# A change to a kernel

A Trainium2 kernel in raw Bass. Each change is traced through the code before it is run; then its result is given, and at the end why.

## The inputs

From the reference program:

~~~python
kernel_name = 'mk_decoder_preln_d2_seqx_r8_a91ad9'
~~~

The reference program's inputs, by name, type and shape:

~~~text
x: float32 [4, 256, 256]
itok_BxS_13_99985: int32 [4, 256]
ctx_2048: float32 [4, 256, 256]
L0_attn_Wq: float32 [256, 256]
L0_attn_bq: float32 [256]
L0_attn_Wk: float32 [64, 256]
L0_attn_bk: float32 [64]
L0_attn_Wv: float32 [64, 256]
L0_attn_bv: float32 [64]
L0_attn_Wo: float32 [256, 256]
L0_attn_bo: float32 [256]
L0_ffn_gate_w: float32 [8, 256]
L0_ffn_w1: float32 [8, 256, 352]
L0_ffn_w2: float32 [8, 176, 256]
L0_ffn_sw1: float32 [176, 256]
L0_ffn_sw2: float32 [176, 256]
L0_ffn_sw3: float32 [256, 176]
L1_attn_in_proj_w: float32 [2112, 256]
L1_attn_conv1d_weight: float32 [1536, 1, 4]
L1_attn_conv1d_bias: float32 [1536]
L1_attn_z_bias: float32 [512]
L1_attn_D: float32 [64]
L1_attn_out_proj_w: float32 [256, 512]
L1_ffn_gate_weight: float32 [8, 256]
L1_ffn_gate_up_weights: float32 [8, 352, 256]
L1_ffn_down_weights: float32 [8, 256, 176]
L1_ffn_shared_gate_up: float32 [704, 256]
L1_ffn_shared_down: float32 [256, 352]
~~~

## The kernel

This version passes the check below. Parts that the changes do not touch are left out, as marked.

~~~python
from contextlib import ExitStack
import numpy as np
import concourse.bass as bass
from concourse import mybir
ALU = mybir.AluOpType
ACT = mybir.ActivationFunctionType
AX = mybir.AxisListType
F32 = mybir.dt.float32
F32R = mybir.dt.float32r
BF16 = mybir.dt.bfloat16
I32 = mybir.dt.int32
U32 = mybir.dt.uint32
P = 128
B, L, D = 4, 256, 256
TOK = B * L
NT = L // P
KD = D // P
EPS = 1e-5
NH, HD = 16, 16
NKV = 4
QSCALE = HD ** -0.5
NEG = -1e30
SLOTS = 6
KQ = SLOTS * HD
VW = 32
VOCAB, E0 = 12500, 4
DVE_EXPERTS = 3
PER_EXPERT = VOCAB // E0
NE, FE = 8, 176
HALF = TOK // 2
TH = HALF // P
GU = 2 * FE
FH = FE // 2
WU = KD * GU + 2 * D
NBK = (2 * HALF + NE * (P - 1)) // P
SHARED = {"C": 1, "F": 2}
FIRST_EXPERT = {"C": 0, "F": 2}
FIRST_SHARED = {"C": NE, "F": 0}
UNITS = {s: NE + n for s, n in SHARED.items()}
SPLITS = {"C": (8, 4, 5, 6, 7, 0, 1, 2, 3), "F": (2, 3, 4, 5, 6, 7, 8, 9, 0, 1)}
SPLIT_EARLY = {"C": 5, "F": 8}
EARLY = KD * (384 + D) + E0 * KD * D + E0 * TOK // 2
AUX = 384 + D + NT * 320
WMOE = 3840
DI, NS, NG, NV = 512, 64, 8, 64
PV = DI // NV
CONV = DI + 2 * NG * NS
CT = CONV // P
KS = 4
NB = 12
HG = 4
NHG = NV // HG
PAIRS = CT // 2
BESIDE_C = 8
FIRST_PAIRS = 8
FIRST_SPLITS = (8, 11)
LATER_SPLITS = (4, 8)
REST = 1
SECOND_SPLITS = (6, 10)
LAG = 5
MUL_LAG = 2
UNIT_SLOTS = ((0, "cb", 0), (3, "state", 0), (3, "at", 1), (6, "y_t", -1), (7, "dz", 1), (8, "dz2", 1), (9, "dy_t", -1),
# ... lines 63 to 66 left out
COMB_SLOTS = (2, 3, 5, 6)
LATER_TURNS = (6, 9)
SECOND_STEPS = ((21, "dt_in"), (22, "dtc"), (23, "dt_p1"), (24, "dt_a1"), (25, "dt_p2"), (26, "dt_a2"), (27, "dt_p3"), (28, "dt_a3"),
                (29, "dt_sum"), (33, "acum"), (34, "acumc"), (37, "last"), (38, "lastc"), (39, "dec_in"), (40, "dec_exp"),
                (41, "ap_hi"), (42, "ap_mid"), (43, "ap_lo"), (44, "ddt"))
BESIDE_C_STEPS = ((4, "dt_in"), (4, "dtc"), (4, "dt_p1"), (5, "dt_a1"), (5, "dt_p2"), (5, "dt_a2"), (6, "dt_p3"), (6, "dt_a3"),
                  (6, "dt_sum"), (7, "acum"), (7, "acumc"), (8, "last"), (8, "lastc"), (8, "dec_in"), (9, "dec_exp"),
                  (9, "ap_hi"), (9, "ap_mid"), (10, "ap_lo"), (10, "ddt"))
PAIR_SLOTS = (((1, "din"), (2, "din2"), (3, "ev"), (5, 1), (6, 2), (8, 3), (9, "th"), (10, "silu")),
              ((4, "din"), (5, "din2"), (6, "ev"), (9, 1), (10, 2), (11, 3), (12, "th"), (13, "silu")),
              ((10, "din"), (11, "din2"), (12, "ev"), (13, 1), (14, 2), (15, 3), (16, "th"), (18, "silu")))
RR = 3 + 3 * HG
GH = NHG // 2
RA = HG * 3 * GH
LOADS_IN_E = {(0, 2): (0,), (0, 6): (1, 2), (0, 10): (3,), (1, 2): (4,), (1, 6): (5, 6), (1, 10): (7,), (2, 2): (8,), (2, 6): (9,)}
SPLITS_IN_E = {(0, 8): (0,), (1, 0): (1,), (1, 4): (2,), (1, 8): (3,), (2, 0): (4,), (2, 4): (5,), (2, 8): (6,), (3, 1): (7,)}
def blocks(s):
    routed = [[("r", hf, j) for j in range(NBK)] for hf in range(2)]
    shared = [[("sh", t, n) for t in range(4 * hf, 4 * hf + 4) for n in range(SHARED[s])] for hf in range(2)]
    order = shared[0] + routed[0] + routed[1] + shared[1] if s == "C" else routed[0] + routed[1] + shared[0] + shared[1]
    return [(s, *b) for b in order]
def schedule(stages):
    steps = []
    after = {s: stages[i + 1] if i + 1 < len(stages) else None for i, s in enumerate(stages)}
    def norm(s, b):
        if after[s] is not None:
            steps.append(("ln", after[s], b))
    def turn(s, b):
        if s is not None and s != "E":
            steps.append(("lt", s, b))
    for b in range(B):
        steps.append(("ln", stages[0], b))
        turn(stages[0], b)
    late, last_norm = [], []
    beside_c = BESIDE_C if "D" in stages and stages[stages.index("D") - 1:stages.index("D")] == "C" else 0
    if stages[0] == "B":
        steps.append(("tokens", "B", 0))
    def din(m):
        steps.extend((kind, "D", divmod(m, PAIRS)) for kind in ("din", "din2", "ev"))
    def taps(m):
        steps.extend(("tap", "D", (*divmod(m, PAIRS), k)) for k in range(1, KS))
    def silu(m):
        steps.append(("th", "D", divmod(m, PAIRS)))
        steps.append(("silu", "D", divmod(m, PAIRS)))
    for s in stages:
        steps.append(("switch", s, 0))
        nxt = after[s]
        if s in "AE":
# ... lines 115 to 132 left out
            for b in range(B):
                for k in range(NB):
# ... lines 135 to 146 left out
                        steps.append(("o_t", s, b - 1))
                    if k == 3 and b:
                        steps.append(("o", s, b - 1))
                        if s == "A" or b < 3:
                            norm(s, b - 1)
                    if k == 2 and b == 0 and nxt == "B":
                        steps.append(("tokens", "B", 0))
                    if k == 6:
                        steps.append(("y_t", s, (b, 0)))
                    if k == 5 and s == "E" and b == 3:
                        norm(s, b - 1)
                    if k == (7 if s == "E" and b < 3 else 9) and b:
                        turn(nxt, b - 1)
                    if s == "E" and nxt == "F":
                        steps.extend(("wload", nxt, i) for i in LOADS_IN_E.get((b, k), ()))
                        steps.extend(("wsplit", nxt, i) for i in SPLITS_IN_E.get((b, k), ()))
                        if (b, k) == (2, 8):
                            steps.append(("gate", nxt, 0))
                        if (b, k) == (2, 10):
                            steps.extend((("rank", nxt, 0), ("route", nxt, 0), ("send", nxt, 0)))
                if b + 1 < B:
                    steps.append(("m_t", s, b + 1))
                steps.append(("y_t", s, (b, 1)))
                if b + 2 < B:
                    steps.append(("stack_t", s, b + 2))
            steps.append(("o_t", s, B - 1))
            steps.append(("o", s, B - 1))
            norm(s, B - 1)
            late.append((nxt, B - 1))
        elif s == "B":
            steps.append(("b_mask", s, 0))
            while late:
                turn(*late.pop(0))
            steps.append(("b_mask", s, 1))
            steps.append(("b_h", s, 0))
            steps.append(("b_h", s, 1))
            steps.extend(("wload", nxt, i) for i in range(UNITS["C"]))
            for b in range(B):
                steps.extend(("wsplit", nxt, i) for i in ((0, 1), (2,), (3,), (4,))[b])
                steps.append(("b_y", s, b))
                if b == 2:
                    turn(nxt, 0)
                    turn(nxt, 1)
                    steps.append(("gate", nxt, 0))
                if b == 3:
                    steps.extend((("rank", nxt, 0), ("route", nxt, 0), ("send", nxt, 0)))
                if b < 2:
                    norm(s, b)
            late.extend((nxt, b) for b in (2, 3))
        elif s in "CF":
            bl = blocks(s)
            n = len(bl)
            last_of = {hf: max(q for q, b in enumerate(bl) if b[1] == "r" and b[2] == hf) for hf in range(2)}
            events = {}
            def at_step(q, *what):
                events.setdefault(q, []).extend(what)
            for i in range(SPLIT_EARLY[s], UNITS[s]):
                at_step((i - SPLIT_EARLY[s]) // 2 if s == "C" else 2 + 2 * (i - SPLIT_EARLY[s]), ("wsplit", s, i))
            if s == "C":
                for b in (2, 3):
                    at_step(b + 1, ("ln", s, b))
                    at_step(b + 3, ("lt", s, b))
            else:
                at_step(0, *(("lt", *l) for l in late))
            late = []
            at_step(8 if s == "C" else 2, ("gate", s, 1))
            at_step(11 if s == "C" else 5, ("rank", s, 1), ("route", s, 1), ("send", s, 1))
            for hf in range(2):
                q = last_of[hf] + 4
                held = s == "C" and hf
                if not held:
                    at_step(q, *(("gath", s, (hf, m)) for m in range(8)))
                    for m in range(8):
                        at_step(q + 2 + m // 2, ("comb", s, (hf, m)))
                    if nxt:
                        at_step(q + 3, ("ln", nxt, 2 * hf))
                        at_step(q + 5, ("ln", nxt, 2 * hf + 1))
            if nxt == "D":
                q = last_of[0] + 4
                at_step(4, ("d_init", nxt, 0))
                at_step(q + 5, ("lt", nxt, 0))
                at_step(q + 7, ("lt", nxt, 1))
                for j, kind in BESIDE_C_STEPS:
                    at_step(q + 7 + (j - 4) * 3 // 2, (kind, nxt, 0))
                for m in range(beside_c):
                    j = q + 6 + m if m < 6 else q + 9 + m - 6
                    j = (q + 6, q + 7, q + 8, q + 9, q + 10, q + 11, q + 12, q + 13)[m]
                    at_step(j, *((kind, nxt, divmod(m, PAIRS)) for kind in ("din", "din2", "ev")))
                    at_step(j + 1, *(("tap", nxt, (*divmod(m, PAIRS), k)) for k in range(1, KS)))
                    at_step(j + 2, *((kind, nxt, divmod(m, PAIRS)) for kind in ("th", "silu")))
            steps.extend(("ld", s, q) for q in range(5))
            steps.extend(("bx", s, q) for q in range(2))
# ... lines 239 to 261 left out
            def put(slot, kind, key):
                slots.setdefault(slot, []).append((kind, s, key))
# ... lines 264 to 313 left out
    def fill(ring, *key):
        at[ring][key] = len(at[ring])
# ... lines 316 to 366 left out
def decoder(nc, A, out, stages="ABCDEF"):
    steps = schedule(stages)
    at = number(steps)
    with ExitStack() as ctx:
        def sb(name, shape, dt=F32):
            return ctx.enter_context(nc.sbuf_tensor("s_" + name, shape, dt))
        def ps(name):
            return ctx.enter_context(nc.psum_tensor(name, [P, 512], F32))
        def sem(name):
            return ctx.enter_context(nc.semaphore(name))
        bank = [ps(f"bank{i}") for i in range(8)]
        V = bank[0:2]
        AR = [bank[2], bank[3], bank[6]]
        S = bank[2:4]
        R = bank[6]
        O = bank[4:6]
        T = bank[7]
        G = bank[0:4]
        Y = bank[5:7]
        XB = bank[2]
        HB = bank[3:5]
# ... lines 388 to 400 left out
        ARENA = 26176
        WIN = ARENA + EARLY + AUX + WMOE
        WOUT = WIN + KD * (CONV + DI + NV)
        HI = {"C": ARENA + KD * (384 + D) - 2 * UNITS["C"] * WU, "F": WOUT + DI // P * D - 2 * UNITS["F"] * WU}
        LO = {s_: HI[s_] + UNITS[s_] * WU for s_ in "CF"}
        NR, NYB, NGB = 3, 3, 4
        WORK = {"C": ARENA + EARLY, "F": 0}
        SPLIT_AT = {s_: WORK[s_] + (NGB + NR + NYB) * D for s_ in "CF"}
        def over(name, base, size, dtype=F32R):
            with ExitStack() as lent:
                lent.enter_context(nc.sbuf_tensor("s_below_" + name, [P, base], F32))
                return lent.enter_context(nc.sbuf_tensor("s_" + name, [P, size], dtype))
# ... lines 413 to 456 left out
        def cut(words, dt=F32, parts=P):
            a = arena[0:parts, at_[0]:at_[0] + words]
            at_[0] += words
            assert at_[0] <= ARENA, at_
            return a if dt is F32 else a.bitcast(dt)
        qf = cut(2 * 512).rearrange("p (c n) -> p c n", c=2)
        stk = cut(2 * 32 * KQ // 2, BF16).rearrange("p (c h s d) -> p c h s d", c=2, h=32, s=SLOTS)
        QT = cut(2 * NH * L // 2, BF16).rearrange("p (c h q) -> p c h q", c=2, h=NH)
        KT = cut(2 * NH * L // 2, BF16).rearrange("p (c h q) -> p c h q", c=2, h=NH)
# ... lines 466 to 469 left out
        MT = cut(L // 2, BF16, 2 * NH)
        NPT = 4
        PT = cut(NPT * 512).rearrange("p (c n) -> p c n", c=NPT)
# ... lines 473 to 486 left out
        NRAW = 2
# ... lines 488 to 491 left out
        NU = B * NT
        AT = cut(2 * P // 2, BF16, RA).rearrange("p (i s) -> p i s", i=2)
        nAT = cut(2 * P // 2, BF16, RA).rearrange("p (i s) -> p i s", i=2)
        RS, RZ = NHG * HG * P // 2, NHG * P // 2
        rows_s = cut(RS, BF16, RR).rearrange("p (j g s) -> p j g s", j=HG, g=NHG)
        rows_z = cut(RZ, BF16, RR).rearrange("p (g z) -> p g z", g=NHG)
        XS = NHG * P
# ... lines 499 to 503 left out
        XD = cut(DI)
        Du = cut(2 * DI).rearrange("p (c n) -> p c n", c=2)
        CBs = cut(2 * NG * P).rearrange("p (c g s) -> p c g s", c=2, g=NG)
        NM = 8
        M4 = cut(4 * 512).rearrange("p (c n) -> p c n", c=4)
        M = [M4[:, c, :] if c < 4 else early[:, (c - 4) * 512:(c - 3) * 512] for c in range(NM)]
# ... lines 510 to 513 left out
        HV = NU * NV // 2
# ... lines 515 to 518 left out
        def half_of(i):
            return i // (NU // 2)
        def words(base, n, size):
            return [mega[:, base + size * i:base + size * (i + 1)] for i in range(n)]
        work = {}
        for s_, base in WORK.items():
            g0 = base + NGB * D
            small = ARENA + 1280 if s_ == "C" else base + 5120
            work[s_] = {
                "gathered": words(base, NGB, D), "rows": words(g0, NR, D), "yb": words(g0 + NR * D, NYB, D),
                **{name: [a[:, D * n:D * (n + 1)] for n in range(2)] for name, a in split[s_].items()},
                "sg": words(small, 2, FE), "act": words(small + 2 * FE, 2, FE)}
            assert g0 + 14 * D <= (WIN if s_ == "C" else HI["F"])
        assert 1280 + 4 * FE <= 2048
        def sems(names):
            return [sem(n) for n in names.split()]
        x_in, const_in, attn_in, ctx_in, tok_in, gate_in, mix_in, hot_in = sems(
            "x_in const_in attn_in ctx_in tok_in gate_in mix_in hot_in")
        NWI = 5
        w_in = [sem(f"w_in{i}") for i in range(NWI)]
        wh_ready, wl_pool, wl_dve, ah_ready, al_ready = sems("wh_ready wl_pool wl_dve ah_ready al_ready")
        stored, init, zero_in = sems("stored init zero_in")
        rows_in = [sem(f"rows_in{i}") for i in range(NR)]
        y_out = [sem(f"y_out{i}") for i in range(NYB)]
        g_in = [sem(f"g_in{i}") for i in range(NGB)]
        sent, bx_full, xh_ready, xl_ready, gu_full, sg_ready, act_ready, bat_full, dn_full, yb_ready, x_moved = sems(
            "sent bx_full xh_ready xl_ready gu_full sg_ready act_ready bat_full dn_full yb_ready x_moved")
        hot_ready, pos_ready = sems("hot_ready pos_ready")
        dv, ac, pl = sems("dv ac pl")
# ... lines 548 to 566 left out
        first = {s: i for i, s in enumerate(stages)}
# ... lines 568 to 571 left out
        def ln_index(s, b):
            return first[s] * B + b
        def attn_index(s, b):
            return attns.index(s) * B + b
        def xn_of(s, b):
            if s == "E":
                k = sum(t < s for t in turned) % 2
                return xnT[:, k].rearrange("p k t -> p (k t)").rearrange("p (n d) -> p n d", d=D)[:, NT * b:NT * b + NT, :]
            return xn[:, b % 2]
        def rounded_off(s, b):
            return xn[:, 0].rearrange("p t d -> p (t d)") if (s, b) == ("E", 0) and begun_in_d else r1
        info, routed_n, x_n, y_n = {}, 0, 0, 0
        for s_ in stages:
            if s_ in "CF":
                for q_, blk in enumerate(blocks(s_)):
# ... lines 587 to 589 left out
                    info[s_, q_] = dict(n=len(info), routed=routed, blk=blk, r=routed_n, x=x_n - (not new_x), new_x=new_x,
                                        y=y_n, new_y=new_x, end_y=end_y)
                    routed_n, x_n, y_n = routed_n + routed, x_n + new_x, y_n + end_y
        n_of_x, moves, move_at, last_move = {}, 0, {}, {}
        for key, f in info.items():
            n_of_x[f["x"]] = f["n"]
        for kind, s_, i_ in steps:
            if kind == "yst" and not info[s_, i_]["routed"] and info[s_, i_]["end_y"]:
                moves += 1
                move_at["sh", info[s_, i_]["y"]] = moves
                last_move[s_, info[s_, i_]["blk"][2] // NT] = moves
            if kind == "comb":
                moves += 1
                move_at[s_, i_] = moves
                last_move[s_, 2 * i_[0] + i_[1] // 4] = moves
        by_y = {f["y"]: f for f in info.values() if f["end_y"]}
        routed_in = {s_: sum(f["routed"] for (t_, _), f in info.items() if t_ == s_) for s_ in "CF"}
        gathers = {}
        for kind, s_, i_ in steps:
            if kind == "gath":
                gathers[s_, i_] = len(gathers)
        moves_before = {"C": 0, "F": max([v for k, v in move_at.items() if k[0] == "C"], default=0)}
        splits_before = {"C": 0, "F": UNITS["C"] * ("C" in first)}
        halves_before = {"C": 0, "F": 2 * ("C" in first)}
        early_before = {"C": 0, "F": SPLIT_EARLY["C"] * ("C" in first)}
        blocks_end = {s_: 1 + max([f["n"] for (t_, _), f in info.items() if t_ == s_], default=-1) for s_ in "CF"}
        y_end = {s_: 1 + max([f["y"] for (t_, _), f in info.items() if t_ == s_], default=-1) for s_ in "CF"}
        def xnT_of(s):
            return xnT[:, turned.index(s) % 2]
        def added(s, b):
            if s in "AE":
                return attn_added, attn_index(s, b) + 1
            if s == "B":
                return y_read, at["Y"][s, b] + 1
            if s in "CF":
                return x_moved, last_move[s, b]
            return v_read, at["V"]["dy", s, NT * b + 1] + 1
        def previous(s):
            if s == "D":
                return yb_ready, y_end["C"]
            return added(stages[first[s] - 1], B - 1)
        def before_d(engine):
            if beside_c and first["C"]:
                engine.wait_ge(*previous("C"))
            elif first["D"] and not beside_c:
                engine.wait_ge(*previous("D"))
        out_v = out.rearrange("b (t p) d -> p (b t) d", p=P)
        xd = [nc.dram_tensor(f"xd{hf}", (NBK * P, D), F32).ap() for hf in range(2)]
        yd = [nc.dram_tensor(f"yd{hf}", (NBK * P, D), F32).ap() for hf in range(2)]
        x_v = A["x"].rearrange("b (t p) d -> p (b t) d", p=P)
        ctx_v = A["ctx"].rearrange("b (t p) d -> p (b t) d", p=P)
        def row(name, n):
            return A[name].rearrange("(a n) -> a n", a=1).to_broadcast([P, n])
        block = ctx.enter_context(nc.Block())
        first_moe = next(s_ for s_ in stages if s_ in "CF")
        def y_stored(s, hf, slot):
            last = max(f["y"] for (t_, _), f in info.items() if t_ == s and f["routed"] and f["blk"][2] == hf)
            return sum(1 for y_, f in by_y.items() if y_ <= last and f["routed"] and y_ % NYB == slot)
        def move_of_gather(k):
            return move_at[next(key for key, n_ in gathers.items() if n_ == k)]
        def stage_of(ring, key):
            return key[0] if ring == "Y" else key[1]
        def stack_end(k, t):
            return at["A"]["stack_t", attns[k // B], k % B, t, 2]
        @block.sync
        def _(sp):
# ... lines 656 to 678 left out
            for kind, s, i in steps:
                if kind == "wload":
# ... lines 681 to 685 left out
                    if w >= NWI:
                        sp.wait_ge(wh_ready, w - NWI + 1)
                    sp.dma_start(wraw[s][:, WU * SPLITS[s][i]:WU * (SPLITS[s][i] + 1)], A["w" + s][SPLITS[s][i]]).then_inc(w_in[w % NWI], 16)
                elif kind == "ld":
                    f = info[s, i]
# ... lines 691 to 700 left out
                elif kind == "yst":
# ... lines 702 to 705 left out
                    if s == "F" and j == 0 and hf == 0 and "C" in first:
                        sp.wait_ge(x_moved, moves_before["F"])
                    sp.wait_ge(yb_ready, f["y"] + 1)
                    sp.dma_start(yd[hf][j * P:(j + 1) * P, :], work[s]["yb"][f["y"] % NYB]).then_inc(y_out[f["y"] % NYB], 16)
# ... lines 710 to 741 left out
        def _(pool):
            g = nc.gpsimd
            own = [0]
            def link(ins):
                own[0] += 1
                ins.then_inc(pl, 1)
                pool.wait_ge(pl, own[0])
            link(g.memset(mhalf[:, :], -0.5))
            for kind, s, i in steps:
# ... lines 751 to 754 left out
                elif kind == "switch" and s in "AE":
                    if first[s]:
                        pool.wait_ge(*previous(s))
                    pool.wait_ge(rstd_ready, B * (first[s] + 1) - (s == "E" and "D" in first))
                    if s == "E" and begun_in_d:
                        pool.wait_ge(stack_ready, NT * (attn_index(s, 0) + 1))
# ... lines 761 to 787 left out
                elif kind == "send":
                    if i == 0 and s == first_moe:
                        pool.wait_ge(zero_in, 32)
                    if s == "F" and "C" in first:
                        pool.wait_ge(bx_full, routed_in["C"])
                    pool.wait_ge(pos_ready, halves_before[s] + i + 1)
                    for t in range(TH):
                        b = 2 * i + t // NT
                        if t % NT == 0:
# ... lines 797 to 800 left out
                elif kind == "gath":
                    hf, m = i
                    k = gathers[s, i]
                    if m == 0:
                        for slot in range(NYB):
                            pool.wait_ge(y_out[slot], 16 * y_stored(s, hf, slot))
                    if k >= NGB:
                        pool.wait_ge(x_moved, move_of_gather(k - NGB))
                    g.indirect_dma_start(work[s]["gathered"][k % NGB], None, yd[hf],
                                         bass.IndirectOffsetOnAxis(pos[:, hf, m:m + 1], 0)).then_inc(g_in[k % NGB], 16)
                elif kind == "wsplit":
                    if i >= SPLIT_EARLY[s] and s == "C":
                        continue
                    w = splits_before[s] + i
                    pool.wait_ge(wh_ready, w + 1)
                    u_ = SPLITS[s][i]
                    g.tensor_tensor(w2[s]["l"][:, WU * u_:WU * (u_ + 1)], wraw[s][:, WU * u_:WU * (u_ + 1)], w2[s]["h"][:, WU * u_:WU * (u_ + 1)].bitcast(F32), ALU.subtract
                                    ).then_inc(wl_pool, 1)
                elif kind == "b_mask":
                    pool.wait_ge(mask_ready, E0 - 2)
                    pool.wait_ge(t_read, at["T"]["lt", s, 2 * i + 1] + 1)
                    for e in range(DVE_EXPERTS, E0):
                        g.tensor_tensor(xm[:, i, e], xnT_of(s)[:, :, i * HALF:(i + 1) * HALF],
# ... lines 824 to 877 left out
        def _(act):
            a = nc.scalar
            own = [0]
            def link(ins):
                own[0] += 1
                ins.then_inc(ac, 1)
                act.wait_ge(ac, own[0])
            def start(s):
                if first[s]:
                    act.wait_ge(*previous(s))
            for kind, s, i in steps:
                if kind == "switch":
                    start(s)
                elif kind == "lt":
                    act.wait_ge(t_full, at["T"]["lt", s, i] + 1)
                    a.copy(xnT_of(s)[:, :, i * L:(i + 1) * L], T[:, :].rearrange("p (k q) -> p k q", k=KD)
                           ).then_inc(t_read, 1)
# ... lines 895 to 939 left out
                elif kind == "gate":
                    act.wait_ge(t_full, at["T"]["gate", s, i] + 1)
                    h = 2 * (s == "F" and "C" in first) + i
                    if h:
                        act.wait_ge(pos_ready, h)
                    a.copy(lg[:, :, :], T[:, 0:TH * NE].rearrange("p (t e) -> p t e", t=TH)).then_inc(t_read, 1)
                    act.wait_ge(gsub_ready, h + 1)
                    a.activation(g2[:, :, :], g1[:, :, :], ACT.Exp).then_inc(gexp_ready, 1)
                elif kind == "wsplit":
                    w = splits_before[s] + i
                    u_ = SPLITS[s][i]
                    act.wait_ge(w_in[w % NWI], 16 * (w // NWI + 1))
                    a.copy(w2[s]["h"][:, WU * u_:WU * (u_ + 1)], wraw[s][:, WU * u_:WU * (u_ + 1)]).then_inc(wh_ready, 1)
                elif kind == "gu":
                    n = info[s, i]["n"]
                    act.wait_ge(gu_full, n + 1)
                    if n >= 2:
                        act.wait_ge(act_ready, n - 1)
                    a.activation(work[s]["sg"][n % 2], G[n % 2][:, 0:FE], ACT.Silu).then_inc(sg_ready, 1)
                elif kind == "bat":
                    n = info[s, i]["n"]
# ... lines 961 to 964 left out
                elif kind == "bx":
# ... lines 966 to 973 left out
                    else:
                        t = f["blk"][2]
                        act.wait_ge(t_read, at["T"]["lt", s, t // NT] + 1)
                        src = xnT_of(s)[:, :, t * P:(t + 1) * P]
                    dst = work[s]["xh"][f["x"] % 2]
# ... lines 979 to 982 left out
                elif kind == "dn":
# ... lines 984 to 987 left out
                    if f["y"] >= NYB:
                        p_ = by_y[f["y"] - NYB]
                        if p_["routed"]:
                            act.wait_ge(y_out[f["y"] % NYB], 16 * sum(1 for y_, g_ in by_y.items() if y_ <= p_["y"]
                                                                    and g_["routed"] and y_ % NYB == f["y"] % NYB))
                        else:
                            act.wait_ge(x_moved, move_at["sh", p_["y"]])
                    a.copy(work[s]["yb"][f["y"] % NYB], Y[f["y"] % 2][:, 0:D]).then_inc(yb_ready, 1)
                elif kind == "ev":
# ... lines 997 to 1096 left out
        def _(pe):
            mm = nc.tensor.matmul
            tr = nc.tensor.transpose
            def t_bank(*key):
                if at["T"][key]:
                    pe.wait_ge(t_read, at["T"][key])
                return T
            def v_bank(*key):
                n = at["V"][key]
                if n >= 2:
                    pe.wait_ge(v_read, n - 1)
                return V[n % 2]
            def a_bank(*key):
                n = at["A"][key]
                if n >= 3:
                    pe.wait_ge(a_read, n - 2)
                return AR[n % 3]
            def o_bank(*key):
                n = at["O"][key]
                if n >= 2:
                    pe.wait_ge(o_read, n - 1)
                return O[n % 2]
            def s_bank(*key):
                n = at["S"][key]
                if n >= 2:
                    pe.wait_ge(e_read, n - 1)
                return S[n % 2]
            def r_bank(*key):
                if at["R"][key]:
                    pe.wait_ge(r_read, at["R"][key])
                return R
# ... lines 1128 to 1133 left out
                bk = O[at["O"]["ssd", s, u] % 2]
                quarter, h = divmod(hg, HG)
                for j in range(HG):
                    ins = mm(bk[j * 32:(j + 1) * 32, quarter * P:(quarter + 1) * P],
                             xsp[u % 2][:, quarter, h, j, :, :].rearrange("p q w -> p (q w)"),
                             M[k % NM][:, j * P:(j + 1) * P], start=(h == 0), stop=(h == HG - 1), skip_group_check=True)
                ins.then_inc(m_used, 1)
            offsets = {}
            def splits_needed(s, routed):
                if s == "C":
                    return (SPLIT_EARLY[s], UNITS[s] - SPLIT_EARLY[s]) if routed else (1, 0)
                return early_before[s] + (SPLIT_EARLY[s] if routed else UNITS[s]), 0
            pe.wait_ge(const_in, 64)
            for kind, s, i in steps:
                if kind == "switch":
                    if first[s]:
                        pe.wait_ge(*previous(s))
                        for ring, read in (("V", v_read), ("A", a_read), ("O", o_read), ("G", g_read),
                                           ("Y", y_read), ("S", e_read), ("R", r_read)):
                            done = sum(1 for key in at[ring] if stage_of(ring, key) in first
                                       and first[stage_of(ring, key)] < first[s])
                            if done:
                                pe.wait_ge(read, done)
# ... lines 1157 to 1162 left out
                    if s == "D":
                        pe.wait_ge(mix_in, 96)
                elif kind == "lt":
                    n = ln_index(s, i)
                    bk = t_bank("lt", s, i)
                    pe.wait_ge(xn_ready, n + 1)
                    for k in range(KD):
# ... lines 1170 to 1173 left out
                elif kind == "qkv_mm" and s == "A":
                    i, t = i
                    pe.wait_ge(t_read, at["T"]["lt", s, i] + 1)
                    bk = v_bank("qkv_mm", s, i, t)
                    for k in range(KD):
# ... lines 1179 to 1326 left out
                elif kind == "gate":
                    bk = t_bank("gate", s, i)
                    pe.wait_ge(t_read, at["T"]["lt", s, 2 * i + 1] + 1)
                    for t in range(TH):
                        for k in range(KD):
# ... lines 1332 to 1407 left out
                elif kind == "din":
# ... lines 1409 to 1412 left out
                    else:
                        bk, full = r_bank("din", s, b, j), r_full
                    pe.wait_ge(t_read, at["T"]["lt", s, b] + 1)
                    for k in range(KD):
                        mm(bk[:, 0:L], win[:, k, 2 * j * P:(2 * j + 1) * P],
# ... lines 1418 to 1433 left out
                elif kind == "dt_in":
                    bk = t_bank("dt_in", s, i)
                    pe.wait_ge(mix_in, 96)
                    pe.wait_ge(t_read, at["T"]["lt", s, 2 * i + 1] + 1)
                    for n in range(NU // 2):
                        u = NU // 2 * i + n
# ... lines 1440 to 1526 left out
        def _(dve):
            v = nc.vector
            own = [0]
            def link(ins):
                own[0] += 1
                ins.then_inc(dv, 1)
                dve.wait_ge(dv, own[0])
            dve.wait_ge(x_in, 64)
            for kind, s, i in steps:
                if kind == "ln":
                    n = ln_index(s, i)
                    c = n % 2
                    if first[s]:
                        dve.wait_ge(*added(stages[first[s] - 1], i))
                    for t in range(NT):
                        link(v.bn_stats(stats[:, c, t, :], x[:, NT * i + t, :]))
# ... lines 1543 to 1546 left out
                    if s != "E":
                        others = [None] + [p_ for p_ in stages[:first[s]] if p_ != "E"]
                        before, b_ = (s, i - 2) if i >= 2 else (others[-1], i + 2)
                        if before:
                            dve.wait_ge(t_full, at["T"]["lt", before, b_] + 1)
                            if before in "CF":
                                dve.wait_ge(sent, 128 * (halves_before[before] + b_ // 2 + 1))
# ... lines 1554 to 1557 left out
                elif kind == "qkv_split":
# ... lines 1559 to 1573 left out
                    else:
                        if k % B == 0:
                            dve.wait_ge(ctx_in, 32)
                        if i == 0 and begun_in_d:
                            dve.wait_ge(xs_ready, PAIRS * B)
                            dve.wait_ge(v_read, at["V"]["state", "D", NT * (B - 1) - 1, 1] + 1)
                            dve.wait_ge(t_full, at["T"]["lt", "D", B - 1] + 1)
                        dve.wait_ge(xn_ready, ln_index(s, i) + 1)
                        v.tensor_scalar(qf[:, t, 0:D], xn_of(s, i)[:, t, :], QSCALE, None, ALU.mult)
# ... lines 1583 to 1662 left out
                elif kind == "b_mask":
                    dve.wait_ge(t_read, at["T"]["lt", s, 2 * i + 1] + 1)
                    for e in range(DVE_EXPERTS):
                        v.tensor_tensor(xm[:, i, e], xnT_of(s)[:, :, i * HALF:(i + 1) * HALF],
# ... lines 1667 to 1685 left out
                elif kind == "gate":
                    h = halves_before[s] + i
                    if h == 0:
                        dve.wait_ge(gate_in, 64)
                    dve.wait_ge(t_read, at["T"]["gate", s, i] + 1)
                    wide = [P, TH, NE]
                    link(v.tensor_reduce(gs[:, :], lg[:, :, :], AX.X, ALU.max))
# ... lines 1693 to 1703 left out
                    v.tensor_tensor(hot[:, :, :].rearrange("p (t m) e -> p t m e", m=2), io,
                                    topf[:, :, :].unsqueeze(3).to_broadcast([P, TH, 2, NE]), ALU.is_equal).then_inc(hot_ready, 1)
                    w_ = wts[:, i]
                    if s == "C":
# ... lines 1708 to 1713 left out
                elif kind == "rank":
                    dve.wait_ge(t_full, at["T"]["rank", s, i] + 1)
                    v.tensor_copy(rk[:, :], T[:, 0:(2 * TH + 1) * NE]).then_inc(t_read, 1)
                elif kind == "route":
                    dve.wait_ge(t_read, at["T"]["rank", s, i] + 1)
                    n_e = rk[:, 2 * TH * NE:(2 * TH + 1) * NE]
                    sq = rt4[:, :].rearrange("p (a b) -> p a b", a=NE)
                    four = consts[:, 0:4].unsqueeze(1).to_broadcast([P, NE, 4])
# ... lines 1722 to 1728 left out
                    link(v.tensor_tensor(nb[:, 2, :], nb[:, 0, :], nb[:, 1, :], ALU.add))
                    m3 = rk[:, 0:2 * TH * NE].rearrange("p (m e) -> p m e", e=NE)
                    link(v.scalar_tensor_tensor(m3, nb[:, 1, :].unsqueeze(1).to_broadcast([P, 2 * TH, NE]), float(P), m3,
                                                ALU.mult, ALU.add))
                    link(v.tensor_tensor(m3, m3, hot[:, :, :], ALU.mult))
                    link(v.tensor_reduce(posf[:, :], m3, AX.X, ALU.add))
                    v.tensor_copy(pos[:, i, :], posf[:, :])
                    link(v.tensor_tensor(le[:, :, :], nb[:, 2, :].unsqueeze(1).to_broadcast([P, NBK, NE]),
                                         consts[:, 4 + 2 * NE:4 + 2 * NE + NBK].unsqueeze(2).to_broadcast([P, NBK, NE]), ALU.is_le))
                    link(v.tensor_reduce(ebf[:, :], le[:, :, :], AX.X, ALU.add))
                    link(v.tensor_scalar(ebf[:, :], ebf[:, :], float(NE - 1), float(WU), ALU.min, ALU.mult))
                    v.tensor_scalar(eb[:, i, :], ebf[:, :], float(FIRST_EXPERT[s] * WU), None, ALU.add).then_inc(pos_ready, 1)
                elif kind == "wsplit":
                    if i < SPLIT_EARLY[s] or s == "F":
                        continue
                    w = splits_before[s] + i
                    dve.wait_ge(wh_ready, w + 1)
                    u_ = SPLITS[s][i]
                    v.tensor_tensor(w2[s]["l"][:, WU * u_:WU * (u_ + 1)], wraw[s][:, WU * u_:WU * (u_ + 1)], w2[s]["h"][:, WU * u_:WU * (u_ + 1)].bitcast(F32), ALU.subtract
                                    ).then_inc(wl_dve, 1)
                elif kind == "gu":
                    n = info[s, i]["n"]
                    dve.wait_ge(sg_ready, n + 1)
                    if n >= 2:
                        dve.wait_ge(bat_full, n - 1)
                    v.tensor_tensor(work[s]["act"][n % 2], G[n % 2][:, FE:GU], work[s]["sg"][n % 2], ALU.mult
                                    ).then_inc(act_ready, 1)
                elif kind == "bat":
# ... lines 1757 to 1760 left out
                elif kind == "bx":
                    f = info[s, i]
                    if not f["new_x"]:
                        continue
                    dve.wait_ge(xh_ready, f["x"] + 1)
                    dst, hi = (work[s][name][f["x"] % 2] for name in ("xl", "xh"))
                    if f["routed"]:
                        v.tensor_tensor(dst, XB[:, 0:2 * P], hi.bitcast(F32), ALU.subtract).then_inc(xl_ready, 1)
                    else:
                        t = f["blk"][2]
                        v.tensor_tensor(dst.rearrange("p (k t) -> p k t", k=KD), xnT_of(s)[:, :, t * P:(t + 1) * P],
                                        hi.bitcast(F32).rearrange("p (k t) -> p k t", k=KD), ALU.subtract).then_inc(xl_ready, 1)
                elif kind == "yst":
                    f = info[s, i]
                    if f["routed"] or not f["end_y"]:
                        continue
                    t = f["blk"][2]
                    dve.wait_ge(yb_ready, f["y"] + 1)
                    v.tensor_tensor(x[:, t, :], x[:, t, :], work[s]["yb"][f["y"] % NYB], ALU.add).then_inc(x_moved, 1)
                elif kind == "comb":
                    hf, m = i
                    k = gathers[s, i]
                    t = TH * hf + m // 2
                    dve.wait_ge(g_in[k % NGB], 16 * (k // NGB + 1))
                    if m % 2:
                        dve.wait_ge(x_moved, move_at[s, (hf, m - 1)])
                    elif s == "F" or hf == 1:
                        dve.wait_ge(x_moved, move_at[s, i] - 1)
                    v.scalar_tensor_tensor(x[:, t, :], work[s]["gathered"][k % NGB], wts[:, hf, m // 2, m % 2:m % 2 + 1],
                                           x[:, t, :], ALU.mult, ALU.add).then_inc(x_moved, 1)
                elif kind == "d_init":
                    before_d(dve)
# ... lines 1793 to 1898 left out
                    def quarters(a):
                        return a.rearrange("p (j g f) -> p g j f", j=HG, g=HG)
# ... lines 1901 to 1911 left out
def layouts(inp):
    bf = np.dtype("bfloat16")
    f = {k: np.asarray(v) for k, v in inp.items()}
    def rows(w):
        return np.ascontiguousarray(w.reshape(-1, P, w.shape[1]).transpose(1, 0, 2))
# ... lines 1917 to 1929 left out
    }
    def unit(gate, up, down):
        gu = np.concatenate([gate, up], 1).reshape(KD, P, GU).transpose(1, 0, 2).reshape(P, KD * GU)
        dn = np.pad(down.reshape(2, FH, D), ((0, 0), (0, P - FH), (0, 0))).transpose(1, 0, 2).reshape(P, 2 * D)
        return np.concatenate([gu, dn], 1)
    w1, w2 = f["L0_ffn_w1"], f["L0_ffn_w2"]
    arrays["wC"] = np.ascontiguousarray(np.stack(
        [unit(w1[e, :, :FE], w1[e, :, FE:], w2[e]) for e in range(NE)]
        + [unit(f["L0_ffn_sw1"].T, f["L0_ffn_sw2"].T, f["L0_ffn_sw3"].T)]))
    gu, sgu, dn = f["L1_ffn_gate_up_weights"], f["L1_ffn_shared_gate_up"], f["L1_ffn_down_weights"]
    fs, sdn = sgu.shape[0] // 2, f["L1_ffn_shared_down"]
    arrays["wF"] = np.ascontiguousarray(np.stack(
        [unit(sgu[n * FE:(n + 1) * FE].T, sgu[fs + n * FE:fs + (n + 1) * FE].T, sdn[:, n * FE:(n + 1) * FE].T)
         for n in range(fs // FE)]
        + [unit(gu[e, :FE].T, gu[e, FE:].T, dn[e].T) for e in range(NE)]))
    i = np.arange(P)
    arrays["ident"] = np.eye(P, dtype=np.float32)
    arrays["identb"] = np.eye(P).astype(bf)
    later = np.where(i[None, :] > i[:, None], NEG, 0.0)
    arrays["masks"] = np.concatenate([np.zeros((P, P)), later], 1).astype(bf)
    arrays["maskt"] = later.T.astype(bf)
    inv = np.float32(10000.0) ** (np.float32(-2.0) * np.arange(HD // 2, dtype=np.float32) / np.float32(HD))
    theta = np.arange(L, dtype=np.float32)[:, None] * inv[None, :].astype(np.float32)
    turn = np.tile(np.cos(theta) + np.sin(theta), (1, 2)).astype(np.float32)
    arrays["rope"] = np.ascontiguousarray(np.concatenate([np.tile(turn * np.float32(QSCALE), (1, NH)), np.tile(turn, (1, NKV))],
                                                         1).reshape(NT, P, -1).transpose(1, 0, 2))
    arrays["consts"] = np.tile(np.concatenate([P * np.arange(4), np.arange(NE), np.zeros(NE), np.arange(NBK)]
# ... lines 1957 to 1959 left out
    arrays["iota"] = np.tile(np.arange(NE, dtype=np.float32), (P, 1))
    arrays["tri"] = np.stack([-(i[:, None] <= i[None, :]).astype(np.float32), -np.ones((P, P), np.float32)], 1)
    arrays["onehot"] = np.tile(np.repeat(np.eye(HG), 3, 0)[:, :, None, None], (1, 1, NHG, P)).astype(bf)
    arrays["ones3"] = np.ones((3, NHG, P)).astype(bf)
    return arrays
def kernel(**inputs):
    import concourse.bacc as bacc
    from concourse.bass_utils import run_bass_kernel_spmd
    nc = bacc.Bacc("TRN2", target_bir_lowering=False, num_devices=1)
    arrays = layouts(inputs)
    args = {n: nc.dram_tensor(f"in_{n}", a.shape, mybir.dt.from_np(a.dtype), kind="ExternalInput").ap()
            for n, a in arrays.items()}
    out = nc.dram_tensor("out_x", (B, L, D), F32, kind="ExternalOutput").ap()
    decoder(nc, args, out)
    r = run_bass_kernel_spmd(nc, [{f"in_{n}": a for n, a in arrays.items()}], core_ids=[0])
    return r.results[0]["out_x"]
~~~

## The check

Each version is built for the chip and then run in the instruction-level simulator with its race detector on. The run must end, and the outputs must be finite and agree with the reference within bounds. A version can fail by a data race, a semaphore race, a deadlock, NaN or inf, wrong values, a read of memory that it has not written, or a refusal by the build. The simulator fills memory that was never written with NaN and refuses most reads of bytes that still belong to an earlier tile. The race detector takes semaphore waits and drains, with what follows from them, as order. Queue order serves between TensorE's matmuls and transposes, except in the row-tile case below; on another engine it does not order a compute instruction's write after an earlier compute instruction's read, whatever the distance. It also counts as data races, when nothing orders them, two engines on one PSUM bank and 32-partition quadrant, reads included; two matmuls from different row tiles of one tiling mode into one bank and quadrant; and two Pool instructions in which different Q7 cores both read or both write the same 16 partitions, the cores being counted from each operand's start partition. A wait on an engine's compute instruction covers its earlier compute instructions. Most reads of SBUF or PSUM bytes last written under another tensor's name are refused, padding included.

## Change 1, to the kernel above

~~~diff
--- before.py
+++ after.py
@@ -34,11 +34,12 @@
 WU = KD * GU + 2 * D
 NBK = (2 * HALF + NE * (P - 1)) // P
 SHARED = {"C": 1, "F": 2}
-FIRST_EXPERT = {"C": 0, "F": 2}
-FIRST_SHARED = {"C": NE, "F": 0}
+FIRST_EXPERT = {"C": 0, "F": 0}
+FIRST_SHARED = {"C": NE, "F": NE}
 UNITS = {s: NE + n for s, n in SHARED.items()}
-SPLITS = {"C": (8, 4, 5, 6, 7, 0, 1, 2, 3), "F": (2, 3, 4, 5, 6, 7, 8, 9, 0, 1)}
-SPLIT_EARLY = {"C": 5, "F": 8}
+SPLITS = {"C": (8, 4, 5, 6, 7, 0, 1, 2, 3), "F": (8, 9, 2, 3, 4, 5, 6, 7, 0, 1)}
+POOL_SPLITS = {"C": (0, 1, 2, 3, 4), "F": (0, 1, 4, 6, 8)}
+SPLIT_EARLY = {"C": 5, "F": 4}
 EARLY = KD * (384 + D) + E0 * KD * D + E0 * TOK // 2
 AUX = 384 + D + NT * 320
 WMOE = 3840
@@ -79,11 +80,11 @@
 GH = NHG // 2
 RA = HG * 3 * GH
 LOADS_IN_E = {(0, 2): (0,), (0, 6): (1, 2), (0, 10): (3,), (1, 2): (4,), (1, 6): (5, 6), (1, 10): (7,), (2, 2): (8,), (2, 6): (9,)}
-SPLITS_IN_E = {(0, 8): (0,), (1, 0): (1,), (1, 4): (2,), (1, 8): (3,), (2, 0): (4,), (2, 4): (5,), (2, 8): (6,), (3, 1): (7,)}
+SPLITS_IN_E = {(3, 1): (0,), (3, 3): (1,), (3, 6): (2,), (3, 9): (3,)}
 def blocks(s):
     routed = [[("r", hf, j) for j in range(NBK)] for hf in range(2)]
     shared = [[("sh", t, n) for t in range(4 * hf, 4 * hf + 4) for n in range(SHARED[s])] for hf in range(2)]
-    order = shared[0] + routed[0] + routed[1] + shared[1] if s == "C" else routed[0] + routed[1] + shared[0] + shared[1]
+    order = shared[0] + routed[0] + routed[1] + shared[1]
     return [(s, *b) for b in order]
 def schedule(stages):
     steps = []
@@ -153,17 +154,17 @@
                         steps.append(("tokens", "B", 0))
                     if k == 6:
                         steps.append(("y_t", s, (b, 0)))
-                    if k == 5 and s == "E" and b == 3:
-                        norm(s, b - 1)
-                    if k == (7 if s == "E" and b < 3 else 9) and b:
+                    if k == (7 if s == "E" else 9) and b and not (s == "E" and b == 3):
                         turn(nxt, b - 1)
                     if s == "E" and nxt == "F":
                         steps.extend(("wload", nxt, i) for i in LOADS_IN_E.get((b, k), ()))
                         steps.extend(("wsplit", nxt, i) for i in SPLITS_IN_E.get((b, k), ()))
-                        if (b, k) == (2, 8):
+                        if (b, k) == (3, 0):
                             steps.append(("gate", nxt, 0))
-                        if (b, k) == (2, 10):
-                            steps.extend((("rank", nxt, 0), ("route", nxt, 0), ("send", nxt, 0)))
+                        if (b, k) == (3, 2):
+                            steps.extend((("rank", nxt, 0), ("route", nxt, 0)))
+                        if (b, k) == (3, 3):
+                            steps.append(("send", nxt, 0))
                 if b + 1 < B:
                     steps.append(("m_t", s, b + 1))
                 steps.append(("y_t", s, (b, 1)))
@@ -171,8 +172,9 @@
                     steps.append(("stack_t", s, b + 2))
             steps.append(("o_t", s, B - 1))
             steps.append(("o", s, B - 1))
-            norm(s, B - 1)
-            late.append((nxt, B - 1))
+            if s == "A":
+                norm(s, B - 1)
+                late.append((nxt, B - 1))
         elif s == "B":
             steps.append(("b_mask", s, 0))
             while late:
@@ -201,16 +203,13 @@
             def at_step(q, *what):
                 events.setdefault(q, []).extend(what)
             for i in range(SPLIT_EARLY[s], UNITS[s]):
-                at_step((i - SPLIT_EARLY[s]) // 2 if s == "C" else 2 + 2 * (i - SPLIT_EARLY[s]), ("wsplit", s, i))
-            if s == "C":
-                for b in (2, 3):
-                    at_step(b + 1, ("ln", s, b))
-                    at_step(b + 3, ("lt", s, b))
-            else:
-                at_step(0, *(("lt", *l) for l in late))
+                at_step((i - SPLIT_EARLY[s]) // 2 if s == "C" else i - SPLIT_EARLY[s], ("wsplit", s, i))
+            for b in (2, 3):
+                at_step(b + 1, ("ln", s, b))
+                at_step(b + 3, ("lt", s, b))
             late = []
-            at_step(8 if s == "C" else 2, ("gate", s, 1))
-            at_step(11 if s == "C" else 5, ("rank", s, 1), ("route", s, 1), ("send", s, 1))
+            at_step(8, ("gate", s, 1))
+            at_step(11, ("rank", s, 1), ("route", s, 1), ("send", s, 1))
             for hf in range(2):
                 q = last_of[hf] + 4
                 held = s == "C" and hf
@@ -534,7 +533,7 @@
             return [sem(n) for n in names.split()]
         x_in, const_in, attn_in, ctx_in, tok_in, gate_in, mix_in, hot_in = sems(
             "x_in const_in attn_in ctx_in tok_in gate_in mix_in hot_in")
-        NWI = 5
+        NWI = 10
         w_in = [sem(f"w_in{i}") for i in range(NWI)]
         wh_ready, wl_pool, wl_dve, ah_ready, al_ready = sems("wh_ready wl_pool wl_dve ah_ready al_ready")
         stored, init, zero_in = sems("stored init zero_in")
@@ -611,7 +610,9 @@
         moves_before = {"C": 0, "F": max([v for k, v in move_at.items() if k[0] == "C"], default=0)}
         splits_before = {"C": 0, "F": UNITS["C"] * ("C" in first)}
         halves_before = {"C": 0, "F": 2 * ("C" in first)}
-        early_before = {"C": 0, "F": SPLIT_EARLY["C"] * ("C" in first)}
+        pool_before, dve_before = {"C": 0, "F": 0}, {"C": 0, "F": 0}
+        if "C" in first:
+            pool_before["F"], dve_before["F"] = len(POOL_SPLITS["C"]), UNITS["C"] - len(POOL_SPLITS["C"])
         blocks_end = {s_: 1 + max([f["n"] for (t_, _), f in info.items() if t_ == s_], default=-1) for s_ in "CF"}
         y_end = {s_: 1 + max([f["y"] for (t_, _), f in info.items() if t_ == s_], default=-1) for s_ in "CF"}
         def xnT_of(s):
@@ -809,7 +810,7 @@
                     g.indirect_dma_start(work[s]["gathered"][k % NGB], None, yd[hf],
                                          bass.IndirectOffsetOnAxis(pos[:, hf, m:m + 1], 0)).then_inc(g_in[k % NGB], 16)
                 elif kind == "wsplit":
-                    if i >= SPLIT_EARLY[s] and s == "C":
+                    if i not in POOL_SPLITS[s]:
                         continue
                     w = splits_before[s] + i
                     pool.wait_ge(wh_ready, w + 1)
@@ -1140,9 +1141,9 @@
                 ins.then_inc(m_used, 1)
             offsets = {}
             def splits_needed(s, routed):
-                if s == "C":
-                    return (SPLIT_EARLY[s], UNITS[s] - SPLIT_EARLY[s]) if routed else (1, 0)
-                return early_before[s] + (SPLIT_EARLY[s] if routed else UNITS[s]), 0
+                n = UNITS[s] if routed else SHARED[s]
+                on_pool = sum(i_ in POOL_SPLITS[s] for i_ in range(n))
+                return pool_before[s] + on_pool, dve_before[s] + n - on_pool
             pe.wait_ge(const_in, 64)
             for kind, s, i in steps:
                 if kind == "switch":
@@ -1739,7 +1740,7 @@
                     link(v.tensor_scalar(ebf[:, :], ebf[:, :], float(NE - 1), float(WU), ALU.min, ALU.mult))
                     v.tensor_scalar(eb[:, i, :], ebf[:, :], float(FIRST_EXPERT[s] * WU), None, ALU.add).then_inc(pos_ready, 1)
                 elif kind == "wsplit":
-                    if i < SPLIT_EARLY[s] or s == "F":
+                    if i in POOL_SPLITS[s]:
                         continue
                     w = splits_before[s] + i
                     dve.wait_ge(wh_ready, w + 1)
@@ -1776,6 +1777,8 @@
                         continue
                     t = f["blk"][2]
                     dve.wait_ge(yb_ready, f["y"] + 1)
+                    if s == "F" and t >= TH:
+                        dve.wait_ge(x_moved, move_at["sh", f["y"]] - 1)
                     v.tensor_tensor(x[:, t, :], x[:, t, :], work[s]["yb"][f["y"] % NYB], ALU.add).then_inc(x_moved, 1)
                 elif kind == "comb":
                     hf, m = i
@@ -1939,9 +1942,9 @@
     gu, sgu, dn = f["L1_ffn_gate_up_weights"], f["L1_ffn_shared_gate_up"], f["L1_ffn_down_weights"]
     fs, sdn = sgu.shape[0] // 2, f["L1_ffn_shared_down"]
     arrays["wF"] = np.ascontiguousarray(np.stack(
-        [unit(sgu[n * FE:(n + 1) * FE].T, sgu[fs + n * FE:fs + (n + 1) * FE].T, sdn[:, n * FE:(n + 1) * FE].T)
-         for n in range(fs // FE)]
-        + [unit(gu[e, :FE].T, gu[e, FE:].T, dn[e].T) for e in range(NE)]))
+        [unit(gu[e, :FE].T, gu[e, FE:].T, dn[e].T) for e in range(NE)]
+        + [unit(sgu[n * FE:(n + 1) * FE].T, sgu[fs + n * FE:fs + (n + 1) * FE].T, sdn[:, n * FE:(n + 1) * FE].T)
+           for n in range(fs // FE)]))
     i = np.arange(P)
     arrays["ident"] = np.eye(P, dtype=np.float32)
     arrays["identb"] = np.eye(P).astype(bf)
~~~

### Trace

1. Hunks in order.
 - Constants: FIRST_EXPERT F=0, FIRST_SHARED F=8; SPLITS["F"] = (8,9,2,3,4,5,6,7,0,1); POOL_SPLITS is new; SPLIT_EARLY F=4. They touch the F weight regions and `wl_pool`, `wl_dve`.
 - SPLITS_IN_E: four splits, all at b=3. `blocks`: F uses C's order.
 - E loop: gate at (3,0), rank and route at (3,2), send at (3,3); the ln of F batches 2 and 3 and the lt of batch 2 leave E.
 - E tail: no norm, no `late`.
 - F events: splits at i-4, ln at 3 and 4, lt at 5 and 6, gate at 8, rank/route/send at 11.
 - NWI 10 (`w_in`, `wh_ready`); `pool_before` and `dve_before`; wsplit filters on Pool and DVE; `splits_needed`.
 - `yst`: new wait on `x_moved`. `layouts`: wF stacked with experts first.

2. Unit numbering. wF[0..7] are now experts and wF[8..9] shared. `eb` takes `FIRST_EXPERT[s] * WU` = 0, and FIRST_SHARED 8 equals NE. The load uses `A["w" + s][SPLITS[s][i]]` into the same unit, so data and address move together. SPLITS["F"] is a permutation of 0..9. The numbering is consistent.

3. Split counts. C: nine splits, Pool 0..4 (5), DVE 5..8 (4), as before. F: Pool takes 0,1,4,6,8, DVE takes 2,3,5,7,9. `splits_needed("F", False)`: n=2, on_pool=2, giving (5+2, 4+0) = (7,4). Routed: n=10, on_pool=5, giving (10,9). The totals reached are 5+5=10 and 4+5=9, so no wait exceeds its increments. Does 7 on `wl_pool` mean splits 0 and 1? Pool runs 0 (E 3,1) and 1 (E 3,3) first, and load order 0,1 is units 8,9, the shared ones. That matches.

4. Halves. ACT copies in step order: w = 9+i, wh_ready 10+i. Pool and DVE wait `wh_ready, w + 1`. E does i=0..3, F steps 0..5 do i=4..9. All are before the first routed block, q=8. Each DVE wait has its ACT copy at the same step, and the loads were issued in E by (2,6). No cycle appears.

5. `w_in` with 10 semaphores. w runs 0..18. w=9 is F's i=0 on w_in[9], first use, threshold 16. w=10..18 reuse w_in[0..8], threshold 32. Before reuse sp waits `wh_ready >= w-9`, 1..9, each implying that ACT passed the earlier wait on that semaphore. One DMA is in flight per semaphore, as the Trainium skill's DMA page demands. The semaphores stay sound.

6. Memory of the F units. EARLY=5376, AUX=1280, WIN=36672, WOUT=40896. HI["F"]=41920-24320=17600, LO=29760. Low part (taken here as the raw buffer; the binding is left out) of unit 8: 39488..40704, unit 9: 40704..41920, which covers wout at 40896. Previously unit 9 was i=7 and w=16, waiting wh_ready >= 12, which needed F splits on ACT in E, after ACT's `start` wait for D. Now unit 9 is i=1, w=10, and waits only wh_ready >= 1. Can the load overwrite wout while D reads it? Lines 681 to 685 can close this, and they are left out. Units 2..6 (i=0..4) were not tied to an F split before either; unit 5 already reached 37056, past WIN, so some wait for D stood there. Whether it covers D's last read cannot be read off. If it is `previous` of E, the order holds.

7. Units 0 and 1 are still i=8,9 at (2,2) and (2,6), raw 29760..32192. Before, w=17 waited wh_ready >= 13, split i=3 at (1,8); now >= 8. Again the left-out lines decide what E reads there.

8. High part of unit 8: 27328..28544, formerly written at (2,8), now (3,1); unit 9, formerly (3,1), now (3,3). Units 2 and 3: formerly (0,8), (1,0), now (3,6), (3,9). Every high write in E is as late as or later than before, on the same ACT queue. Units 0 and 1 (17600..20032) are written in F after ACT's switch wait for `attn_added`. The F work area ends at 5120+4*176+704=6528 or below, under 17600.

9. F ln batches 2, 3 at steps 3, 4. DVE waits `added("E", i)`, then t_full of lt F 0 or 1, then `sent, 128*(2+0+1)` = 384. C gives 256, F half 0 gives 128 more from send at (3,3). Pool reaches it: rank and route stand at (3,2), so pos_ready 3 precedes. The removed `norm` and `turn` of E leave each batch exactly one ln and one lt: 0 and 1 at (1,3), (1,7), (2,3), (2,7); 2 and 3 in F. Gate 0 at (3,0) follows lt 1. Gate 1 at step 8 follows lt 3 at step 6. Every wait points back in step order.

10. Does lt F still write into live xn of E? Its buffer is an xnT half, and lt 2 and 3 are now later than E altogether; lt 0 and 1 keep their slots. No new overlap.

11. F blocks: 8 shared, 30 routed (NBK=2040//128=15), 8 shared; n=46. last_of = 22 and 37. First F `bx` is shared: ACT waits t_read of lt t//2, with t in 0..3, ready. The first routed `ld` is q=8, issued on sp into rows at words 1024..1792 of the arena, where E's qf and stk lie. The guard for E's end stands in 691 to 700, left out; C already begins with shared blocks through those lines.

12. Adds to x. Half 0: shared yst first, one per tile, after yb_ready, which follows PE's `attn_added` wait; comb then waits `move_at[s, i] - 1`. Half 1: gath at q=41, comb at 43..46, mixed with shared yst for t=4..7. Could DVE write after an unfinished write to x[:, t]? Comb with even m waits for every earlier move, odd m for its partner; the new line `dve.wait_ge(x_moved, move_at["sh", f["y"]] - 1)` does the same for yst. All increments come from DVE in step order, so the waits cannot exceed what precedes.

13. Pool blocks at gath m=4 until comb m=0 at step 43; that comb needs only g_in of m=0 and earlier moves, so no ring. ACT's `dn` waits for the move three outputs back, earlier too. The last comb event is step 46 against n=46; the loop range is in 239 to 261, left out. Trailing dn and yst steps suggest that it runs past n, but this is not shown.

14. `last_move` takes the last move in step order per batch, so the output wait follows both adds.

15. Forecast: no printed line yields a fault. The riskiest new access is the early load of unit 9 over wout, where the loosened wh_ready wait leaves the left-out wait of `wload` to order it; a data race is the likeliest alternative. The new mixed adds to x are closed by the added `x_moved` wait. A pass is expected.

Verdict before the run: it passes the check (chance of passing: 68 in 100).

### Result

The version passed the check. It also gave the right result on a Trainium2 chip.

## Why change 1 passed

A near version failed with a data race:

~~~text
RaceCondition: Single-core race (core 0)
READ(s_x) without proper synchronization with prior op WRITE(s_x) which is DVE instruction #1361, but this READ is only synchronized with DVE instructions through #1360.
[cut]
~~~

From that version to this one:

~~~diff
--- before.py
+++ after.py
@@ -1778,4 +1778,6 @@
                     t = f["blk"][2]
                     dve.wait_ge(yb_ready, f["y"] + 1)
+                    if s == "F" and t >= TH:
+                        dve.wait_ge(x_moved, move_at["sh", f["y"]] - 1)
                     v.tensor_tensor(x[:, t, :], x[:, t, :], work[s]["yb"][f["y"] % NYB], ALU.add).then_inc(x_moved, 1)
                 elif kind == "comb":
~~~

The place easiest to break is `x[:, t, :]` in F's second half, where the adds of `comb` and the shared `yst` now interleave. F takes C's order, with the half-1 shared blocks last: the half-1 routed blocks end at 37, the half-1 combs stand at steps 43 to 46, and shared tiles 4 to 7 end at blocks 39, 41, 43 and 45. Both kinds read, add to and write back the tile on DVE.

Without the new line a `yst` waits only for `yb_ready`, which comes from ACT and need not cover an odd `comb` just before it. `dve.wait_ge(x_moved, move_at["sh", f["y"]] - 1)` makes the `yst` wait for every earlier move. The near version lacks only this wait. Its READ of `s_x` is synchronized through #1360 but not with the write #1361: likely a shared `yst` straight after an odd `comb` of its tile; the message does not name the reader.

The deciding rule is the check's, that a VectorE access dependent on an earlier VectorE write needs a wait or an explicit drain, or what follows from them. The Vector engine page agrees that DRAIN does not make a same-engine read-after-write safe.

In the old F order the half-1 combs stood at steps 35 to 38, before the yst of blocks 39 to 45. Later combs' waits covered tiles 4 to 6, and ACT's `x_moved` wait in `dn`, three outputs back, covered tile 7.

The trace in hindsight. The forecast was right. Step 12 decided it: it asks whether DVE could write x after an unfinished write and closes that with the added `x_moved` line.

Step 8 overcounts in "5120+4*176+704=6528": `act` begins at `small + 2 * FE` and holds 2*176 words, so sg and act end at 5120+4*176 = 5824; 704 was counted twice. As an upper bound ("or below") it holds, and the conclusion, under 17600, stands.

Step 11 names one buffer too many: if the cuts start at word 0, which is not printed, `qf` takes words 0..1024 and the rows at 1024..1792 lie in `stk` alone.

Steps 6, 7, 11 and 13 rested on left-out lines. The pass settles, for the simulator's run, the doubts over the early load of unit 9 beside `wout`, over units 0 and 1, over the row loads and over the last combs at step 46.

To carry over. When blocks are reordered so that two kinds of in-place add to one tile interleave on VectorE, check that each add waits for the completion of the last write to that tile, not just for its new operand.
